# A change to a kernel

A Trainium2 kernel in raw Bass. Each change is traced through the code before it is run; then its result is given, and at the end why.

## The inputs

From the reference program:

~~~python
kernel_name = 'mk_early_fusion_d1_tok_img768_r4_755968'
~~~

The reference program's inputs, by name, type and shape:

~~~text
x: float32 [32, 64, 64, 3]
txt: float32 [32, 32, 192]
L0_tok_W: float32 [768, 192]
L0_tok_b: float32 [192]
L0_tok_pos_emb: float32 [16, 192]
L0_attn_Wq: float32 [192, 192]
L0_attn_bq: float32 [192]
L0_attn_Wk: float32 [192, 192]
L0_attn_bk: float32 [192]
L0_attn_Wv: float32 [192, 192]
L0_attn_bv: float32 [192]
L0_attn_Wo: float32 [192, 192]
L0_attn_bo: float32 [192]
L0_ffn_gate_w: float32 [8, 192]
L0_ffn_w13: float32 [8, 1024, 192]
L0_ffn_w2: float32 [8, 192, 512]
L0_ffn_norm_w: float32 [8, 192]
~~~

## The kernel

This version passes the check below. Parts that the changes do not touch are left out, as marked.

~~~python
from contextlib import ExitStack
import numpy as np
import concourse.bass as bass
from concourse import mybir
F32 = mybir.dt.float32
F32R = mybir.dt.float32r
BF16 = mybir.dt.bfloat16
U32 = mybir.dt.uint32
ALU = mybir.AluOpType
ACT = mybir.ActivationFunctionType
AX = mybir.AxisListType
P = 128
B, IMG, PATCH, CH = 32, 64, 16, 3
NPATCH = (IMG // PATCH) ** 2
PDIM = PATCH * PATCH * CH
PK = PDIM // P
NTXT = 32
S = NPATCH + NTXT
D = 192
D0, D1 = P, D - P
HEADS, HD = 12, 16
N = B * S
HALF = 64
GROUPS = 4
GT = 3
GP = 4
NT = GROUPS * GT
NPAIR = GROUPS * GP
GTOK = GT * P
E, H = 8, 512
MH = H // P
CAP = -(-5 * 2 * N // (4 * E))
CC, CR = 4, CAP // 4
ROW = D + E + 2
W_COL, ID_COL, RMS_COL = D, D + E, D + E + 1
FAR = 1.0e5
LN_EPS, RMS_EPS = 1e-5, 1e-6
assert CAP == 480 and N == 1536 and GTOK == 2 * S * GP
ORDER = [0, 2, 4, 6, 1, 3, 5, 7, 8, 10, 9, 11]
VCOLS = np.concatenate([np.arange(h * HD, (h + 1) * HD) for h in ORDER])
EVEN_ODD = np.concatenate([np.arange(h * HD, (h + 1) * HD) for h in ORDER[0::2] + ORDER[1::2]])
MULTIPLIED = {0: 2, 2: 3, 3: 4, 4: 5, 5: 6, 6: 7, 7: 8, 9: 9, 10: 10, 11: 11}
X_TURNED = {j - 1: t for j, t in MULTIPLIED.items() if t >= GT}
TURNED = {0: 1, **{j + 1: t for j, t in MULTIPLIED.items()}}
PROJECTED = {GP * (t // GT) + t % GT + 3: t for t in range(NT)}
STATISTICS = {1: 1, 4: 2, 7: 3}
ROUTED = {6: 0, 10: 1, 14: 2, 16: 3}
SCATTERED = {7: (0,), 8: (1,), 9: (2,), 11: (3,), 12: (4,), 13: (5,), 15: (6, 7), 16: (8,)}
LATE = 9
HALVED = (E - 1,)
STEPS = [2 * MH if e in HALVED else MH for e in range(E)]
FIRST = [sum(STEPS[:e]) for e in range(E + 1)]
BATCHES = [(0, 1, 2), (3, 4, 5), (6, 7, 8), (9,), (10, 11)]
EXP0, POW0 = 0, E
ONE0, EPS0 = POW0 + 2 * GT, POW0 + 2 * GT + 3
# ... lines 56 to 58 left out
SMALL = SPARE0 + CC
def shape_constants():
# ... lines 61 to 77 left out
    experts = np.tile(np.arange(E, dtype=np.float32), (P, 1))
    small = RMS_EPS / 4
    line = [-0.5] * GT + [0.5] * GT + [1.0, 1.0 + small, 1.0] + [LN_EPS, small * LN_EPS, LN_EPS] + [-1.0] * GT
    power = np.tile(np.array(line, np.float32), (P, 1))
# ... lines 82 to 86 left out
    c["places"] = np.tile(np.arange(CAP, dtype=np.float32), (P, 1))
    return c
def last_tile(j):
    return GT * (j // GP) + min(j % GP, GT - 1)
def pairs_for(t):
    return GP * (t // GT) + t % GT + 2
def part(e, i):
    return slice(i // MH * CAP // 2, (i // MH + 1) * CAP // 2) if e in HALVED else slice(0, CAP)
def build(nc, patches, hinit, posb, tokb, tokw, wqkg, wv, wo, wot, gate, w13, w2, normw,
          rope, mask, small, order, ident, places, out):
    slots = nc.dram_tensor("slots", (E * CAP, ROW), F32, kind="Internal").ap()
    with ExitStack() as ctx:
        def sb(name, shape, dt=F32):
            return ctx.enter_context(nc.sbuf_tensor(name, shape, dt))
        def sem(name):
            return ctx.enter_context(nc.semaphore(name))
# ... lines 103 to 108 left out
        small_sb = sb("small_sb", [P, SMALL])
# ... lines 110 to 137 left out
        zn = blank[0:CR, o0 + 2 * CC * D:o0 + 2 * CC * D + CC * 2 * P].rearrange("p (c d) -> p c d", c=CC)
# ... lines 139 to 143 left out
        zs = keys[0:CR, 0:E * CC * ROW].rearrange("p (e c r) -> p e c r", e=E, c=CC)
        h_all = sb("h_all", [P, NT, D])
# ... lines 146 to 157 left out
        sm = sb("sm", [P, HEADS * S])
        mx = sb("mx", [P, HEADS])
        pr = sb("pr", [P, 2, HEADS, HALF])
        pT = sb("pT", [P, 2, HEADS // 2, P])
        rden = sb("rden", [P, HEADS])
        att = sb("att", [P, 2 * P])
        oT = sb("oT", [P, 2, 2, GTOK])
        st2 = sb("st2", [P, 6])
        mv2 = sb("mv2", [P, GT, 2])
        vp = sb("vp", [P, 2, 3])
        dev2 = sb("dev2", [P, NT, 3])
        rows = sb("rows", [P, NT, ROW])
        first = sb("first", [P, GT])
        late_z = [xn[:, 0, :], xn[:, 1, :], qp[:, 0:2 * P]]
        gx = sb("gx", [P, NT, E])
        lg = sb("lg", [P, NT, E])
        top = sb("top", [P, NT, E])
        choice = sb("choice", [P, NT, E], U32)
        chosen = sb("chosen", [P, GT, 2])
# ... lines 177 to 201 left out
        sc = [ctx.enter_context(nc.psum_tensor(f"scores{i}", [P, 2, 512], F32)) for i in range(2)]
        b4 = ctx.enter_context(nc.psum_tensor("bank4", [P, 512], F32))
        b5 = ctx.enter_context(nc.psum_tensor("bank5", [P, 512], F32))
        b6 = ctx.enter_context(nc.psum_tensor("bank6", [P, 512], F32))
        b7 = ctx.enter_context(nc.psum_tensor("bank7", [P, 512], F32))
        up_bank = [sc[0][:, 0, :], sc[0][:, 1, :], sc[1][:, 0, :], sc[1][:, 1, :]]
        qk_o, attn_o = b4[:, 0:2 * D + E], [b7[:, 0:P], b7[:, P:2 * P]]
        q_o, k_o = sc[1][:, 0, 0:3 * P], sc[1][:, 1, 0:2 * P]
        v_o, x_o = b5[:, 0:D], [b5[:, 0:P], b5[:, P:2 * P]]
        val_o = b6[:, 0:HEADS * (HD + 1)]
        proj_o, gate_o, pos_o = b7[:, 0:D + E], b7[:, 2 * P:3 * P], b6[:, 2 * P:3 * P]
        s_idle = sem("idle_operand_ready")
        s_patch = [sem(f"patches{g}_in") for g in range(GROUPS)]
        s_tokw = sem("tokw_in"); s_posb = sem("posb_in"); s_tokb = sem("tokb_in")
        s_h0 = [sem(f"text{t}_in") for t in range(GT)]; s_h = sem("other_text_in")
        s_ident = sem("ident_in"); s_small = sem("small_in")
        s_wqkg = [sem("wqkg0_in"), sem("wqkg1_in")]
        s_rope = [sem(f"rope_phase{i}_in") for i in range(GT)]
        s_mask = sem("mask_in"); s_order = sem("order_in")
        s_wv = [sem("wv0_in"), sem("wv1_in")]
        s_wo = [sem("wo0_in"), sem("wo1_in")]
# ... lines 223 to 244 left out
        s_vp2 = sem("variance2_ready"); s_pw = sem("rstd2_rms_ready"); s_row = sem("row_ready")
# ... lines 246 to 252 left out
        s_zs = [sem(f"rows_of_expert{e}_in") for e in range(E)]
        s_zn = sem("z_scaled"); s_zt = sem("z_turned"); s_zh = sem("z_high"); s_z = sem("z_ready")
# ... lines 255 to 296 left out
            def load_w13(e):
                at = s_raw[e % 2]
                sp.dma_start(rawa_sb[e % 2], w13[e * D:e * D + P, :]).then_inc(at, 16)
                for lo in (0, D1):
                    sp.dma_start(rawb_sb[e % 2][lo:lo + D1, :], w13[e * D + P:(e + 1) * D, :]).then_inc(at, 16)
            def load_w2(e):
                sp.dma_start(w2_sb[:, e % 2, :, :],
                             w2[e * H:(e + 1) * H, :].rearrange("(m p) d -> p m d", p=P)).then_inc(s_w2[e % 2], 16)
# ... lines 305 to 309 left out
            def residual(lo, hi):
                sp.wait_ge(s_res, hi)
                sp.dma_start(ho[:, lo:hi, :], h_all[:, lo:hi, :]).then_inc(s_h_out, 16)
            residual(0, 6)
            residual(6, 9)
            def gather(e):
                sp.dma_start(zs[:, e, :, :],
                             slots[e * CAP:(e + 1) * CAP, :].rearrange("(c p) r -> p c r", p=CR)).then_inc(s_zs[e], 16)
# ... lines 318 to 332 left out
        def _(pe):
            def stay_warm(n):
                for _ in range(n):
                    pe.matmul(sc[0][:, 0, :], idle_sb[:, 0:P], idle_sb[:, :], start=True, stop=True)
            def patch_product(g, bank):
                for k in range(PK):
                    mm = pe.matmul(bank[:, 0:D], patch_sb[:, k, g * P:(g + 1) * P], tokw_sb[:, k, :],
                                   start=(k == 0), stop=(k == PK - 1))
                mm.then_inc(s_pe_tok, 1)
            def turn_x(t):
                pe.wait_ge(s_xn, t + 1)
                if t >= 1:
                    pe.wait_ge(s_xT, t)
                for n in range(2):
                    mm = pe.transpose(x_o[n], xn[:, t % 2, n * P:(n + 1) * P], ident_sb[:, :])
                mm.then_inc(s_xt, 1)
            def qk_product(t):
                pe.wait_ge(s_xT, t + 1)
                if t >= 1:
                    pe.wait_ge(s_rot, t)
                g, lo = (t // GT) % 2, (t % GT) * P
                pe.matmul(qk_o, xT[:, 0, g, lo:lo + P], wqkg0_sb[:, :], start=True, stop=False)
                pe.matmul(qk_o, xT[0:D1 + 1, 1, g, lo:lo + P], wqkg1_sb[:, :], start=False, stop=True).then_inc(s_qkp, 1)
# ... lines 356 to 368 left out
            def v_product(j):
                pe.wait_ge(s_xT, max([GT] + [t + 1 for i, t in X_TURNED.items() if i <= j]))
                if j >= 1:
                    pe.wait_ge(s_v, 2 * j)
                g, lo = (j // GP) % 2, (j % GP) * 2 * S
                for two in range(2):
                    for n, w in enumerate((wv0_sb, wv1_sb)):
                        for odd in range(2):
                            mm = pe.matmul(v_o[odd * HALF:odd * HALF + S, two * D // 2:(two + 1) * D // 2],
                                           xT[0:(P, D1 + 1)[n], n, g, lo + two * S:lo + (two + 1) * S],
                                           w[:, odd * D // 2:(odd + 1) * D // 2], start=(n == 0), stop=(n == 1))
                mm.then_inc(s_vp, 1)
            def scores(j):
                pe.wait_ge(s_qT, last_tile(j) + 1)
                pe.wait_ge(s_kbd, 4 * (last_tile(j) + 1))
                if j >= 1:
                    pe.wait_ge(s_sh, j)
                bank = sc[0]
                g, at = (j // GP) % 2, (j % GP) * 2 * S
# ... lines 388 to 401 left out
            def turn_probs(j):
                pe.wait_ge(s_exp, j + 1)
                for p in range(HEADS // 2):
                    mm = pe.transpose(sc[1][:, p // 3, (p % 3) * P:(p % 3 + 1) * P],
                                      pr[:, j % 2, 2 * p:2 * p + 2, :].rearrange("p a b -> p (a b)"), ident_sb[:, :])
                    if p % 3 == 2:
                        mm.then_inc(s_pt, 1)
            def values(j):
                pe.wait_ge(s_pT, 2 * (j + 1))
                pe.wait_ge(s_v, 2 * (j + 1))
                if j >= 1:
                    pe.wait_ge(s_att, j)
                if j >= GP + 1:
                    pe.wait_ge(s_posr, 4 if j == NPAIR - 1 else (j - 1) // GP)
                w = 2 * (HD + 1)
                for p in range(HEADS // 2):
                    for two in range(2):
                        lo = two * HALF
                        mm = pe.matmul(val_o[lo:lo + HALF, p * w:(p + 1) * w], pT[:, j % 2, p, lo:lo + HALF],
                                       vbd[:, j % 2, two, p, :, :].rearrange("p a b -> p (a b)"), start=True, stop=True)
                mm.then_inc(s_pv, 1)
            def turn_attention(j):
                pe.wait_ge(s_att, j + 1)
                if j >= 1:
                    pe.wait_ge(s_oT, j)
                for n in range(2):
                    mm = pe.transpose(attn_o[n][:, 0:HALF + S], att[0:HALF + S, n * P:(n + 1) * P], ident_sb[0:HALF + S, 0:HALF + S])
                mm.then_inc(s_ot, 1)
            def project(t):
                pe.wait_ge(s_oT, pairs_for(t))
                if t >= 1:
                    pe.wait_ge(s_lg, t)
                else:
                    pe.wait_ge(s_wogc, 2)
                g, lo = (t // GT) % 2, (t % GT) * P
                pe.matmul(proj_o, oT[:, 0, g, lo:lo + P], wo0_sb[:, :], start=True, stop=False)
                pe.matmul(proj_o, oT[0:D1 + 1, 1, g, lo:lo + P], wo1_sb[:, :], start=False, stop=True).then_inc(s_proj, 1)
            def positions(b, bank):
                pe.wait_ge(s_hots, b + 1)
                if b >= 1:
                    pe.wait_ge(s_posr, b)
                pe.wait_ge(s_att, (5, 9, 13, 15, 16)[b])
                n = len(BATCHES[b])
                at = BATCHES[b][0] % GT
                for i in range(n):
                    for q in range(i):
                        pe.matmul(bank[:, i * E:(i + 1) * E], every_sb[:, :], hots[:, at + q, :], start=(q == 0), stop=False)
                    pe.matmul(bank[:, i * E:(i + 1) * E], before_sb[:, :], hots[:, at + i, :], start=(i == 0), stop=True)
                for q in range(n):
                    mm = pe.matmul(bank[:, n * E:(n + 1) * E], every_sb[:, :], hots[:, at + q, :], start=(q == 0), stop=(q == n - 1))
                mm.then_inc(s_pos, 1)
# ... lines 453 to 482 left out
            for j in range(NPAIR + 2):
# ... lines 484 to 498 left out
                if j >= 2:
                    pe.wait_ge(s_wogc, 2)
                    if any(i < j for i in PROJECTED):
                        pe.wait_ge(s_lg, max(t + 1 for i, t in PROJECTED.items() if i < j))
                    turn_attention(j - 2)
                if j == 0:
# ... lines 505 to 507 left out
                    pe.matmul(gate_o[:, 0:E], mean_sb[:, :], gate_sb[:, 0, :], start=True, stop=False)
                    pe.matmul(gate_o[:, 0:E], mean_sb[0:D1, :], gate_sb[0:D1, 1, :], start=False, stop=True).then_inc(s_gmean, 1)
                if j == 1:
                    for n in range(2):
# ... lines 512 to 519 left out
                    if j >= 1:
                        pe.wait_ge(s_pT, 2 * j)
                    turn_qk(TURNED[j])
                if j in PROJECTED:
                    project(PROJECTED[j])
                if j in X_TURNED:
                    pe.wait_ge(s_v, 2 * j)
                    turn_x(X_TURNED[j])
                if j in ROUTED:
                    positions(ROUTED[j], pos_o)
            def turn(e):
                pe.wait_ge(s_zn, e + 1)
                if e >= 1:
                    pe.wait_ge(s_z, 2 * e)
                for n, bank in enumerate((b4, b5)):
                    for c in range(CC):
                        mm = pe.transpose(bank[:, c * CR:(c + 1) * CR], zn[:, c, n * P:(n + 1) * P],
                                          ident_sb[0:CR, 0:CR])
                    mm.then_inc(s_zt, 1)
# ... lines 539 to 557 left out
            def down(e, c, parts):
                par = e % 2
                o = (b6, b7)[c // 2][0:CR, (c % 2) * D:(c % 2 + 1) * D]
                if e == E - 1:
                    o = (b6, b7, b4, b5)[c][0:CR, 0:D]
                if c < 2 and parts[0] == 0:
                    pe.wait_ge(s_w2[par], 16 * (e // 2 + 1))
                if len(parts) == MH and e in HALVED:
                    pe.wait_ge(s_hT, FIRST[e] + MH)
                for m in parts:
                    mm = pe.matmul(o, hT[:, m, c * CR:(c + 1) * CR], w2_sb[:, par, m, :], start=(m == 0), stop=(m == MH - 1))
                return mm
            def expert(e):
# ... lines 571 to 588 left out
                if e not in HALVED:
                    if e >= 1:
                        pe.wait_ge(s_yw, CC * (e - 1) + 2)
                    down(e, 0, (0, 1, 2))
                    if e >= 1:
                        pe.wait_ge(s_yw, CC * e)
                    down(e, 2, (0, 1, 2))
                    pe.wait_ge(s_hT, FIRST[e + 1])
# ... lines 597 to 602 left out
                elif e + 1 < E:
                    pe.wait_ge(s_yw, CC * e)
                    down(e, 2, (0, 1, 2))
                    pe.wait_ge(s_hT, FIRST[e + 1])
# ... lines 607 to 614 left out
            def late_product(t):
                pe.wait_ge(s_latez, t - LATE + 1)
                pe.wait_ge(s_onehot, t - LATE + 1)
                for n, bank in enumerate((b4, b5)):
                    mm = pe.matmul(bank[:, 0:CAP], late_z[t - LATE][:, n * P:(n + 1) * P], late_hot[:, t - LATE, :],
                                   start=(t == LATE), stop=(t == NT - 1))
                    if t == NT - 1:
                        mm.then_inc(s_zt, 1)
            stay_warm(2)
            pe.wait_ge(s_v, 2 * NPAIR)
            late_product(9)
            stay_warm(6)
            positions(4, pos_o)
            stay_warm(4)
            late_product(10)
            pe.wait_ge(s_zn, 1)
            for n, bank in enumerate((b4, b5)):
                for c in range(CC):
                    pe.matmul(bank[:, c * CR:(c + 1) * CR], zn[:, c, n * P:(n + 1) * P], ident_sb[0:CR, 0:CR],
                              start=False, stop=False)
            late_product(11)
            for e in range(E):
                expert(e)
        @block.scalar
        def _(act):
            act.dma_start(h_all[:, 0, :], hinit[:, 0, :]).then_inc(s_h0[0], 16)
            act.dma_start(posb_sb[:, :], posb).then_inc(s_posb, 16)
            act.dma_start(tokb_sb[:, :], tokb).then_inc(s_tokb, 16)
            act.dma_start(ident_sb[:, :], ident).then_inc(s_ident, 16)
            act.dma_start(small_sb[:, :], small).then_inc(s_small, 16)
            act.dma_start(mask_sb[:, :], mask).then_inc(s_mask, 16)
            for t in range(1, GT):
                act.dma_start(h_all[:, t, :], hinit[:, t, :]).then_inc(s_h0[t], 16)
            act.dma_start(gate_sb[:, 0, :], gate[0:P, :]).then_inc(s_gatew[0], 16)
            act.dma_start(gate_sb[0:D1, 1, :], gate[P:D, :]).then_inc(s_gatew[1], 16)
            act.dma_start(orderf_sb[:, :], order).then_inc(s_order, 16)
            def copy_x(t):
                g, lo = (t // GT) % 2, (t % GT) * P
                act.wait_ge(s_xt, t + 1)
                act.copy(xT[:, :, g, lo:lo + P], b5[:, 0:2 * P].rearrange("p (n k) -> p n k", n=2)).then_inc(s_xT, 1)
            def copy_q(t):
                g, lo = (t // GT) % 2, (t % GT) * P
                act.wait_ge(s_qt, t + 1)
                act.copy(qT[:, g, :, lo:lo + P], q_o.rearrange("p (n k) -> p n k", n=3)).then_inc(s_qT, 1)
            def copy_k(t):
                g, lo = (t // GT) % 2, (t % GT) * P
                act.wait_ge(s_kt, t + 1)
                for n in range(4):
                    act.copy(kbd[32 * n:32 * n + 32, g, :, n, lo:lo + P],
                             k_o[32 * n:32 * n + 32, :].rearrange("p (b k) -> p b k", b=2)).then_inc(s_kbd, 1)
            def copy_v(j):
                act.wait_ge(s_vp, j + 1)
                if j >= 2:
                    act.wait_ge(s_pv, j - 1)
                for odd in range(2):
                    lo = odd * HALF
                    act.copy(vbd[lo:lo + S, j % 2, :, :, odd, 0:HD],
                             v_o[lo:lo + S, :].rearrange("p (a b d) -> p a b d", a=2, d=HD)).then_inc(s_v, 1)
            def exponent(j):
                act.wait_ge(s_sh, j + 1)
                if j >= 2:
                    act.wait_ge(s_pt, 2 * (j - 1))
                act.activation(pr[:, j % 2, :, 0:S], sm[:, :].rearrange("p (h k) -> p h k", k=S), ACT.Exp,
                               scale=HD ** -0.5).then_inc(s_exp, 1)
            def copy_probs(j):
                if j >= 2:
                    act.wait_ge(s_pv, j - 1)
                for r in range(2):
                    act.wait_ge(s_pt, 2 * j + r + 1)
                    act.copy(pT[:, j % 2, 3 * r:3 * r + 3, :].rearrange("p a b -> p (a b)"),
                             sc[1][:, r, 0:3 * P]).then_inc(s_pT, 1)
            def copy_attention(j):
                g, lo = (j // GP) % 2, (j % GP) * 2 * S
                act.wait_ge(s_ot, j + 1)
                act.copy(oT[:, :, g, lo:lo + 2 * S].rearrange("p n (a b) -> p n a b", a=2),
                         b7[:, 0:2 * P].rearrange("p (n a b) -> p n a b", n=2, a=2)[:, :, :, 0:S]).then_inc(s_oT, 1)
            def weight(b):
                n, at = len(BATCHES[b]), BATCHES[b][0] % GT
                act.wait_ge(s_gap, b + 1)
                act.activation(ratio[:, at:at + n], gapd[:, at:at + n], ACT.Exp).then_inc(s_ratio, 1)
            def split_high(e, n):
                par = e % 2
                if n == 0:
                    act.wait_ge(s_raw[par], 48 * (e // 2 + 1))
                if e >= 2 and n == 0:
                    act.wait_ge(s_up, FIRST[e - 1])
                act.copy((wah, wbh)[n][:, par, :], (rawa_sb, rawb_sb)[n][par]).then_inc(s_wh, 1)
# ... lines 702 to 707 left out
            for j in range(NPAIR + 2):
# ... lines 709 to 718 left out
                    for n, w in enumerate((P, D1 + 1)):
                        act.wait_ge(s_wo[n], 16)
                        act.wait_ge(s_wog, 1)
                        act.copy((wo0_sb, wo1_sb)[n][:, D:D + E], gate_o[0:w, n * E:(n + 1) * E]).then_inc(s_wogc, 1)
                if j in X_TURNED:
                    copy_x(X_TURNED[j])
                if j in TURNED:
                    copy_k(TURNED[j])
                    copy_q(TURNED[j])
                if j in ROUTED:
                    weight(ROUTED[j])
                if 12 <= j < 16:
                    split_high(*divmod(j - 12, 2))
                if j == NPAIR + 1:
                    weight(4)
            def prepare(e):
                par = e % 2
                act.wait_ge(s_zt, 2 * e + 1)
                if e >= 2:
                    act.wait_ge(s_up, FIRST[e - 1])
                act.mul(z0h[:, par, :], b4[:, 0:CAP], nw0_sb[:, e:e + 1]).then_inc(s_zh, 1)
                act.wait_ge(s_zt, 2 * e + 2)
                act.mul(z1[:, par, :], b5[:, 0:CAP], nw1_sb[:, e:e + 1]).then_inc(s_zh, 1)
            def weigh_x(e):
                act.wait_ge(s_zs[e], 16 if e else 32)
                if e >= 2:
                    act.wait_ge(s_add, 64 * (e - 1))
                for c in range(CC):
                    ins = act.mul(yw[e % 2][:, c, :], zs[:, e, c, 0:D], zs[:, e, c, W_COL + e:W_COL + e + 1])
                ins.then_inc(s_xw, 1)
            for n in range(3):
                act.wait_ge(s_nw[n], 16)
            prepare(0)
            for e in range(E):
                for i in range(STEPS[e]):
                    some = part(e, i)
                    act.wait_ge(s_up, FIRST[e] + i + 1)
                    if e >= 1 or i >= 2:
                        act.wait_ge(s_hT, FIRST[e] + i - 1)
                    act.activation(sg[:, i % 2, some], up_bank[2 * (i % 2)][:, some], ACT.Silu).then_inc(s_silu, 1)
                    if 1 <= e < E - 1 and i < 2:
                        split_high(e + 1, i)
# ... lines 761 to 765 left out
        def _(dve):
# ... lines 767 to 788 left out
            def patch_tokens(g, bank):
                dve.wait_ge(s_pe_tok, g + 1)
                dve.tensor_tensor(ptok_sb[:, g, :], bank[:, 0:D], posb_sb[:, :], ALU.add).then_inc(s_ptok, 1)
# ... lines 792 to 806 left out
            def norm1(t):
                if t >= 2:
                    dve.wait_ge(s_xt, t - 1)
                if t >= GT:
                    dve.wait_ge(s_rstd1, GT + t // GT)
                dve.tensor_scalar(xn[:, t % 2, 0:D], h_all[:, t, :], mv[:, t:t + 1, 0], dev1[:, 0, t:t + 1],
                                  ALU.subtract, ALU.mult).then_inc(s_xn, 1)
            def rotate(t):
                i = t % GT
                dve.wait_ge(s_qkp, t + 1)
                if t < GT:
                    dve.wait_ge(s_rope[i], 16)
                if t >= 1:
                    dve.wait_ge(s_k, t)
                    dve.wait_ge(s_q, t)
                dve.tensor_scalar(gx[:, t, :], qk_o[:, 2 * D:2 * D + E], dev1[:, 1, t:t + 1], None, ALU.mult)
                q2 = qk_o[:, 0:2 * D]
                cos = rope_sb[:, i, 0, :].unsqueeze(1).to_broadcast([P, 2, D])
                dve.tensor_tensor(rc[:, :].rearrange("p (a d) -> p a d", a=2), q2.rearrange("p (a d) -> p a d", a=2),
                                  cos, ALU.mult)
                pairs = q2.rearrange("p (a n two) -> p a n two", a=2, two=2)
                rs4 = rs[:, :].rearrange("p (a n two) -> p a n two", a=2, two=2)
                sin = rope_sb[:, i, 1, :].rearrange("p (n two) -> p n two", two=2)
                for k in range(2):
                    ins = dve.tensor_tensor(rs4[:, :, :, k], pairs[:, :, :, 1 - k],
                                            sin[:, :, k].unsqueeze(1).to_broadcast([P, 2, D // 2]), ALU.mult)
                ins.then_inc(s_rot, 1)
            def shift(j):
                dve.wait_ge(s_sc, j + 1)
                if j >= 1:
                    dve.wait_ge(s_exp, j)
                both = sc[0][:, :, :].rearrange("p a c -> p (a c)")
                three = both[:, 0:768].rearrange("p (g c) -> p g c", c=256)[:, :, 0:4 * S]
                four = three.rearrange("p g (h k) -> p g h k", k=S)
                dve.tensor_reduce(mx[:, :].rearrange("p (g h) -> p g h", g=3), four, AX.X, ALU.max).then_inc(s_mx, 1)
                dve.wait_ge(s_mx, j + 1)
                dve.tensor_tensor(sm[:, :].rearrange("p (g h k) -> p g h k", g=3, k=S), four,
                                  mx[:, :].rearrange("p (g h) -> p g h", g=3).unsqueeze(3).to_broadcast([P, 3, 4, S]),
                                  ALU.subtract).then_inc(s_sh, 1)
            def divide(j):
                dve.wait_ge(s_pv, j + 1)
                o4 = val_o.rearrange("p (h d) -> p h d", h=HEADS)
                dve.reciprocal(rden[:, :], o4[:, :, HD]).then_inc(s_den, 1)
                dve.wait_ge(s_den, j + 1)
                if j >= 1:
                    dve.wait_ge(s_ot, j)
                dve.tensor_tensor(att[:, 0:D].rearrange("p (h d) -> p h d", h=HEADS), o4[:, :, 0:HD],
                                  rden[:, :].unsqueeze(2).to_broadcast([P, HEADS, HD]),
                                  ALU.mult).then_inc(s_att, 1)
            steps = [0]
            def link(ins):
                steps[0] += 1
                ins.then_inc(sC, 1)
                dve.wait_ge(sC, steps[0])
            def residual(t):
                dve.wait_ge(s_proj, t + 1)
                ht = h_all[:, t, :]
                dve.tensor_tensor(ht, proj_o[:, 0:D], ht, ALU.add).then_inc(s_res, 1)
                dve.tensor_tensor(lg[:, t, :], proj_o[:, D:D + E], gx[:, t, :], ALU.add).then_inc(s_lg, 1)
                dve.wait_ge(s_res, t + 1)
                link(dve.bn_stats(st2[:, :], ht))
                link(dve.bn_aggr(mv2[:, t % GT, :], st2[:, :]))
                dve.scalar_tensor_tensor(vp[:, t % 2, :], small_sb[:, ONE0:ONE0 + 3], mv2[:, t % GT, 1:2],
                                         small_sb[:, EPS0:EPS0 + 3], ALU.mult, ALU.add).then_inc(s_vp2, 1)
                dve.wait_ge(s_lg, t + 1)
                dve.max(top[:, t, :], lg[:, t, :]).then_inc(s_top, 1)
                dve.wait_ge(s_top, t + 1)
                dve.max_index(choice[:, t, :], top[:, t, :], lg[:, t, :]).then_inc(s_choice, 1)
            def norm2(t):
                dve.wait_ge(s_pw, t + 1)
                dve.tensor_scalar(rows[:, t, 0:D], h_all[:, t, :], mv2[:, t % GT, 0:1], dev2[:, t, 0:1],
                                  ALU.subtract, ALU.mult).then_inc(s_row, 1)
            def late_rows(t):
                dve.wait_ge(s_pw, t + 1)
                z, mean, scale = late_z[t - LATE], mv2[:, t % GT, 0:1], dev2[:, t, 1:2]
                dve.tensor_scalar(z[:, 0:P], h_all[:, t, 0:P], mean, scale, ALU.subtract, ALU.mult)
                dve.tensor_scalar(z[:, P:2 * P].rearrange("p (two d) -> p two d", two=2),
                                  h_all[:, t, P:D].unsqueeze(1).to_broadcast([P, 2, D1]), mean, scale,
                                  ALU.subtract, ALU.mult).then_inc(s_latez, 1)
            def route(b):
                tiles = BATCHES[b]
                n, lo, hi = len(tiles), tiles[0], tiles[-1] + 1
                some = slice(lo % GT, lo % GT + n)
                if b >= 1:
                    dve.wait_ge(s_slot, min(b, 3))
                    dve.wait_ge(s_weights, min(b, 3))
                dve.wait_ge(s_choice, hi)
                link(dve.tensor_copy(chosen[:, some, :], choice[:, lo:hi, 0:2]))
                ex = small_sb[:, EXP0:EXP0 + E].unsqueeze(1).to_broadcast([P, 2 * n, E])
                link(dve.tensor_tensor(hot[:, some, :, :].rearrange("p a b e -> p (a b) e"), ex,
                                       chosen[:, some, :].rearrange("p a b -> p (a b)").unsqueeze(2).to_broadcast([P, 2 * n, E]),
                                       ALU.is_equal))
                dve.tensor_tensor(hots[:, some, :], hot[:, some, 0, :], hot[:, some, 1, :], ALU.add).then_inc(s_hots, 1)
            def gap(b):
                tiles = BATCHES[b]
                n, lo, hi = len(tiles), tiles[0], tiles[-1] + 1
                some = slice(lo % GT, lo % GT + n)
                link(dve.tensor_tensor(gapd[:, some], top[:, lo:hi, 1], top[:, lo:hi, 0], ALU.subtract))
                dve.wait_ge(s_pw, hi)
                dve.tensor_tensor(gapd[:, some], gapd[:, some], dev2[:, lo:hi, 0], ALU.mult).then_inc(s_gap, 1)
            def assign(b, bank):
                tiles = BATCHES[b]
                n, lo, hi = len(tiles), tiles[0], tiles[-1] + 1
                some = slice(lo % GT, lo % GT + n)
                dve.wait_ge(s_pos, b + 1)
                link(dve.tensor_tensor(pos[:, 0:n, :], bank[:, 0:n * E].rearrange("p (a e) -> p a e", e=E),
                                       count[:, :].unsqueeze(1).to_broadcast([P, n, E]), ALU.add))
                dve.tensor_tensor(count[:, :], bank[:, n * E:(n + 1) * E], count[:, :], ALU.add).then_inc(s_posr, 1)
                link(dve.tensor_tensor(posk[:, 0:n, :, :], hot[:, some, :, :],
                                       pos[:, 0:n, :].unsqueeze(2).to_broadcast([P, n, 2, E]), ALU.mult))
                link(dve.tensor_reduce(pk[:, 0:2 * n], posk[:, 0:n, :, :].rearrange("p a b e -> p (a b) e"), AX.X, ALU.add))
                dve.scalar_tensor_tensor(base[:, 0:2 * n], chosen[:, some, :].rearrange("p a b -> p (a b)"), float(CAP),
                                         pk[:, 0:2 * n], ALU.mult, ALU.add)
                link(dve.tensor_scalar(over[:, 0:2 * n], pk[:, 0:2 * n], float(CAP), FAR, ALU.is_ge, ALU.mult))
                dve.tensor_tensor(slot[:, 2 * lo:2 * hi], over[:, 0:2 * n], base[:, 0:2 * n], ALU.add).then_inc(s_slot, 1)
                if lo >= LATE:
                    dve.wait_ge(s_places, 16)
                    dve.wait_ge(s_slot, b + 1)
                    link(dve.tensor_reduce(first[:, some], slot[:, 2 * lo:2 * hi].rearrange("p (a k) -> p a k", k=2), AX.X, ALU.min))
                    for t in tiles:
                        i = t - LATE
                        dve.tensor_scalar(late_hot[:, i, :], places_sb, first[:, i:i + 1], None, ALU.is_equal).then_inc(s_onehot, 1)
            def split_rest(e, n):
                par = e % 2
                dve.wait_ge(s_wh, 2 * e + n + 1)
                if n == 0:
                    dve.tensor_tensor(wal[:, par, :], rawa_sb[par], wah[:, par, :].bitcast(F32), ALU.subtract).then_inc(s_wl, 1)
                else:
                    dve.tensor_tensor(wbl[:, par, :], rawb_sb[par], wbh[:, par, :].bitcast(F32), ALU.subtract).then_inc(s_wl, 1)
            def scale(e):
                dve.wait_ge(s_zs[e], 16)
                if e >= 1:
                    dve.wait_ge(s_zt, 2 * e)
                if e >= 1:
                    dve.tensor_copy(tok[:, e, :], zs[:, e, :, ID_COL]).then_inc(s_tok, 1)
                rms = zs[:, e, :, RMS_COL:RMS_COL + 1]
                dve.tensor_tensor(zn[:, :, 0:D], zs[:, e, :, 0:D], rms.to_broadcast([CR, CC, D]), ALU.mult)
                dve.tensor_tensor(zn[:, :, D:2 * P], zs[:, e, :, D0:D], rms.to_broadcast([CR, CC, D1]),
                                  ALU.mult).then_inc(s_zn, 1)
            patch_tokens(0, b7)
            for t in range(GT):
# ... lines 948 to 966 left out
            for j in range(NPAIR + 2):
# ... lines 968 to 971 left out
                if j < NPAIR:
                    shift(j)
                if j == 0:
                    dve.wait_ge(s_gmean, 1)
                    for n in range(2):
                        w = (P, D1)[n]
                        dve.tensor_tensor(gatec_sb[0:w, n, :], gate_sb[0:w, n, :], gate_o[0:w, 0:E], ALU.subtract).then_inc(s_gatec, 1)
                    dve.wait_ge(s_order, 16)
                    dve.tensor_copy(before_sb[:, :], orderf_sb[:, :])
                if j - 2 in PROJECTED:
                    norm2(PROJECTED[j - 2])
                if j in ROUTED:
                    route(ROUTED[j])
                    gap(ROUTED[j])
                if j in STATISTICS:
                    g = STATISTICS[j]
                    if g == 1:
                        dve.wait_ge(s_ptok_in, 16 * (GTOK // S))
                    statistics(range(GT * g, GT * (g + 1)), GT + g - 1)
                if j in X_TURNED:
                    norm1(X_TURNED[j])
                if j in MULTIPLIED:
                    rotate(MULTIPLIED[j])
                if j in ROUTED:
                    assign(ROUTED[j], pos_o)
                if 13 <= j < 17:
                    split_rest(*divmod(j - 13, 2))
                if j == NPAIR:
                    late_rows(9)
            late_rows(10)
            residual(11)
            route(4)
            scale(0)
            late_rows(11)
            assign(4, pos_o)
            gap(4)
            norm2(10)
            norm2(11)
            def z_rest(e):
                par = e % 2
                dve.wait_ge(s_zh, 2 * e + 1)
                dve.scalar_tensor_tensor(z0l[:, par, :], b4[:, 0:CAP], nw0_sb[:, e:e + 1],
                                         z0h[:, par, :].bitcast(F32), ALU.mult, ALU.subtract).then_inc(s_z, 1)
                dve.wait_ge(s_zh, 2 * e + 2)
                low = z1[D1:P, par, :]
                dve.scalar_tensor_tensor(low, b5[D1:P, 0:CAP], nw1_sb[D1:P, e:e + 1],
                                         low.bitcast(F32), ALU.mult, ALU.subtract).then_inc(s_z, 1)
            def weigh(e, c):
                o = (b6, b7)[c // 2][0:CR, (c % 2) * D:(c % 2 + 1) * D]
                if e == E - 1:
                    o = (b6, b7, b4, b5)[c][0:CR, 0:D]
                    dve.wait_ge(s_down, 2 * e + c + 1)
                elif c % 2 == 0:
                    dve.wait_ge(s_down, 2 * e + c // 2 + 1)
                dve.scalar_tensor_tensor(yw[e % 2][:, c, :], o, zs[:, e, c, W_COL + e:W_COL + e + 1], yw[e % 2][:, c, :],
                                         ALU.mult, ALU.add).then_inc(s_yw, 1)
            z_rest(0)
            for e in range(E):
                more = e + 1 < E
                for i in range(STEPS[e]):
# ... lines 1032 to 1035 left out
                    dve.tensor_tensor(hT[:, i % MH, some], sg[:, i % 2, some], up_bank[2 * (i % 2) + 1][:, some],
                                      ALU.mult).then_inc(s_hT, 1)
                    if more and i == (0 if e else MH - 1):
                        scale(e + 1)
# ... lines 1040 to 1047 left out
                if e == 0:
                    dve.wait_ge(s_zs[0], 32)
                    dve.tensor_copy(tok[:, e, :], zs[:, e, :, ID_COL]).then_inc(s_tok, 1)
                dve.wait_ge(s_xw, e + 1)
                for c in range(2 if e in HALVED else 0, CC):
                    weigh(e, c)
        @block.gpsimd
        def _(pool):
            pool.memset(keys[:, 0:4 * 4 * GTOK], 0.0).then_inc(s_kzero, 1)
            def rstd(tiles, n):
                lo, hi = tiles[0], tiles[-1] + 1
                pool.wait_ge(s_var1, n + 1)
                pool.tensor_tensor(dev1[:, :, lo:hi], ve1[:, :, lo:hi],
                                   small_sb[:, POW0:POW0 + 2 * GT].rearrange("p (a b) -> p a b", a=2)[:, :, 0:hi - lo],
                                   ALU.pow).then_inc(s_rstd1, 1)
            def rotated(t):
                pool.wait_ge(s_rot, t + 1)
                if t >= 1:
                    pool.wait_ge(s_kt, t)
                pool.tensor_tensor(kk[:, 0:D], rc[:, D:2 * D], rs[:, D:2 * D], ALU.add)
                pool.tensor_tensor(kk[:, D:2 * P], rc[:, D + D0:2 * D], rs[:, D + D0:2 * D], ALU.add).then_inc(s_k, 1)
                if t >= 1:
                    pool.wait_ge(s_qt, t)
                def four(x):
                    return x[:, 0:P].rearrange("p (j par d) -> p par j d", par=2, d=HD)
                def two(x):
                    return x[:, P:D].rearrange("p (j par d) -> p par j d", par=2, d=HD)
                pool.tensor_tensor(qp[:, 0:288].rearrange("p (par x) -> p par x", x=144)[:, :, 0:P].rearrange(
                    "p par (j x) -> p par j x", x=32)[:, :, :, 0:HD], four(rc), four(rs), ALU.add)
                pool.tensor_tensor(qp[:, 256:416].rearrange("p (par x) -> p par x", x=80)[:, :, 0:64].rearrange(
                    "p par (j x) -> p par j x", x=32)[:, :, :, 0:HD], two(rc), two(rs), ALU.add).then_inc(s_q, 1)
            def power2(t):
                pool.wait_ge(s_vp2, t + 1)
                pool.tensor_tensor(dev2[:, t, :], vp[:, t % 2, :], small_sb[:, POW0 + GT - 2:POW0 + GT + 1],
                                   ALU.pow).then_inc(s_pw, 1)
                pool.wait_ge(s_pw, t + 1)
                pool.tensor_tensor(rows[:, t, RMS_COL:RMS_COL + 1], dev2[:, t, 1:2], dev2[:, t, 2:3], ALU.mult).then_inc(s_rms, 1)
            def weights(b):
                tiles = BATCHES[b]
                n, lo, hi = len(tiles), tiles[0], tiles[-1] + 1
                some = slice(lo % GT, lo % GT + n)
                pool.wait_ge(s_hots, b + 1)
                pool.wait_ge(s_ratio, b + 1)
                pool.tensor_scalar(total[:, some], ratio[:, some], 1.0, None, ALU.add).then_inc(s_share, 1)
                pool.wait_ge(s_share, 4 * b + 1)
                pool.tensor_tensor(wts[:, some, 0], total[:, some], small_sb[:, NEG0:NEG0 + n], ALU.pow).then_inc(s_share, 1)
                pool.wait_ge(s_share, 4 * b + 2)
                pool.tensor_tensor(wts[:, some, 1], wts[:, some, 0], ratio[:, some], ALU.mult).then_inc(s_share, 1)
                pool.wait_ge(s_share, 4 * b + 3)
                pool.tensor_tensor(wk[:, some, :, :], hot[:, some, :, :],
                                   wts[:, some, :].unsqueeze(3).to_broadcast([P, n, 2, E]), ALU.mult).then_inc(s_share, 1)
                pool.wait_ge(s_share, 4 * b + 4)
                pool.tensor_tensor(rows[:, lo:hi, W_COL:W_COL + E], wk[:, some, 0, :], wk[:, some, 1, :],
                                   ALU.add).then_inc(s_weights, 1)
            def scatter(t):
                pool.wait_ge(s_slot, [t in tiles for tiles in BATCHES].index(True) + 1)
                pool.wait_ge(s_weights, [t in tiles for tiles in BATCHES].index(True) + 1)
                pool.wait_ge(s_rms, t + 1)
                pool.wait_ge(s_row, t + 1)
                for k in range(2):
                    pool.indirect_dma_start(
                        out=slots, out_offset=bass.IndirectOffsetOnAxis(ap=slot[:, 2 * t + k:2 * t + k + 1], axis=0),
                        in_=rows[:, t, :], in_offset=None,
                        bounds_check=E * CAP - 1, oob_is_err=False).then_inc(s_late if t >= LATE else s_disp, 16)
            pool.wait_ge(s_small, 16)
            pool.memset(zero_sb, 0.0).then_inc(s_zeroed, 1)
            pool.wait_ge(s_zeroed, 1)
            pool.tensor_copy(zero_sb[:, :, ID_COL], small_sb[0:CR, SPARE0:SPARE0 + CC]).then_inc(s_zero, 1)
            for t in range(GT):
                rstd((t,), t)
            pool.tensor_copy(rows[:, :, ID_COL], small_sb[:, IDS0:IDS0 + NT]).then_inc(s_ids, 1)
            rotated(0)
            rotated(1)
            pool.wait_ge(s_ids, 1)
            for j in range(NPAIR + 2):
                if j == GP:
                    pool.wait_ge(s_cleared, 16)
                for t in SCATTERED.get(j, ()):
                    scatter(t)
                if j - 1 in PROJECTED:
                    power2(PROJECTED[j - 1])
                if j in STATISTICS:
                    g = STATISTICS[j]
                    rstd(range(GT * g, GT * (g + 1)), GT + g - 1)
                if j in MULTIPLIED:
                    rotated(MULTIPLIED[j])
                if j in ROUTED:
                    weights(ROUTED[j])
            power2(11)
            weights(4)
            pool.wait_ge(s_zs[0], 16)
            for t in range(LATE, NT):
                scatter(t)
            pool.wait_ge(s_h_out, 64)
            for e in range(E):
                pool.wait_ge(s_tok, e + 1 if e >= 2 else 2)
                if e >= 1:
                    pool.wait_ge(s_add, 64 * e)
                for c in range(CC):
                    pool.wait_ge(s_yw, CC * e + c + 1)
                    pool.indirect_dma_start(
                        out=out, out_offset=bass.IndirectOffsetOnAxis(ap=tok[:, e, c:c + 1], axis=0),
# ... lines 1150 to 1152 left out
_INS = ["patches", "hinit", "posb", "tokb", "tokw", "wqkg", "wv", "wo", "wot", "gate", "w13", "w2", "normw",
        "rope", "mask", "small", "order", "ident", "places"]
def kernel(x, txt, L0_tok_W, L0_tok_b, L0_tok_pos_emb, L0_attn_Wq, L0_attn_bq, L0_attn_Wk, L0_attn_bk,
# ... lines 1156 to 1164 left out
    arrays = {
        "patches": flat.transpose(1, 0, 2),
        "hinit": hinit.reshape(NT, P, D).transpose(1, 0, 2),
        "posb": np.tile(a["L0_tok_pos_emb"], (P // NPATCH, 1)),
        "tokb": np.tile(a["L0_tok_b"][None, :], (P, 1)),
# ... lines 1170 to 1184 left out
    for name in _INS:
        arr = np.ascontiguousarray(arrays[name])
        feeds[f"in_{name}"] = arr
        args.append(nc.dram_tensor(f"in_{name}", arr.shape, mybir.dt.from_np(arr.dtype), kind="ExternalInput").ap())
    args.append(nc.dram_tensor("out_rows", (N + CAP, D), F32, kind="ExternalOutput").ap())
# ... lines 1190 to 1193 left out
~~~

## The check

Each version is built for the chip and then run in the instruction-level simulator with its race detector on. The run must end, and the outputs must be finite and agree with the reference within bounds. A version can fail by a data race, a semaphore race, a deadlock, NaN or inf, wrong values, a read of memory that it has not written, or a refusal by the build. The simulator fills memory that was never written with NaN and refuses most reads of bytes that still belong to an earlier tile. The race detector takes semaphore waits and drains, with what follows from them, as order. Queue order serves between TensorE's matmuls and transposes, except in the row-tile case below; on another engine it does not order a compute instruction's write after an earlier compute instruction's read, whatever the distance. It also counts as data races, when nothing orders them, two engines on one PSUM bank and 32-partition quadrant, reads included; two matmuls from different row tiles of one tiling mode into one bank and quadrant; and two Pool instructions in which different Q7 cores both read or both write the same 16 partitions, the cores being counted from each operand's start partition. A wait on an engine's compute instruction covers its earlier compute instructions. Most reads of SBUF or PSUM bytes last written under another tensor's name are refused, padding included.

## Change 1, to the kernel above

~~~diff
--- before.py
+++ after.py
@@ -210,6 +210,7 @@
         v_o, x_o = b5[:, 0:D], [b5[:, 0:P], b5[:, P:2 * P]]
         val_o = b6[:, 0:HEADS * (HD + 1)]
         proj_o, gate_o, pos_o = b7[:, 0:D + E], b7[:, 2 * P:3 * P], b6[:, 2 * P:3 * P]
+        late_pos = sc[0][:, 1, 0:P]
         s_idle = sem("idle_operand_ready")
         s_patch = [sem(f"patches{g}_in") for g in range(GROUPS)]
         s_tokw = sem("tokw_in"); s_posb = sem("posb_in"); s_tokb = sem("tokb_in")
@@ -412,7 +413,7 @@
                 if j >= 1:
                     pe.wait_ge(s_att, j)
                 if j >= GP + 1:
-                    pe.wait_ge(s_posr, 4 if j == NPAIR - 1 else (j - 1) // GP)
+                    pe.wait_ge(s_posr, (j - 1) // GP)
                 w = 2 * (HD + 1)
                 for p in range(HEADS // 2):
                     for two in range(2):
@@ -440,7 +441,10 @@
                 pe.wait_ge(s_hots, b + 1)
                 if b >= 1:
                     pe.wait_ge(s_posr, b)
-                pe.wait_ge(s_att, (5, 9, 13, 15, 16)[b])
+                if b < 3:
+                    pe.wait_ge(s_att, GP * b + 5)
+                else:
+                    pe.wait_ge(s_sh, NPAIR)
                 n = len(BATCHES[b])
                 at = BATCHES[b][0] % GT
                 for i in range(n):
@@ -526,7 +530,7 @@
                     pe.wait_ge(s_v, 2 * j)
                     turn_x(X_TURNED[j])
                 if j in ROUTED:
-                    positions(ROUTED[j], pos_o)
+                    positions(ROUTED[j], pos_o if j < NPAIR else late_pos)
             def turn(e):
                 pe.wait_ge(s_zn, e + 1)
                 if e >= 1:
@@ -624,7 +628,7 @@
             pe.wait_ge(s_v, 2 * NPAIR)
             late_product(9)
             stay_warm(6)
-            positions(4, pos_o)
+            positions(4, late_pos)
             stay_warm(4)
             late_product(10)
             pe.wait_ge(s_zn, 1)
@@ -725,12 +729,10 @@
                 if j in TURNED:
                     copy_k(TURNED[j])
                     copy_q(TURNED[j])
-                if j in ROUTED:
+                if j in ROUTED and j < NPAIR:
                     weight(ROUTED[j])
-                if 12 <= j < 16:
-                    split_high(*divmod(j - 12, 2))
-                if j == NPAIR + 1:
-                    weight(4)
+                if 11 <= j < 15:
+                    split_high(*divmod(j - 11, 2))
             def prepare(e):
                 par = e % 2
                 act.wait_ge(s_zt, 2 * e + 1)
@@ -748,6 +750,14 @@
                 ins.then_inc(s_xw, 1)
             for n in range(3):
                 act.wait_ge(s_nw[n], 16)
+            act.wait_ge(s_zs[0], 16)
+            for c in range(CC):
+                rms = zs[:, 0, c, RMS_COL:RMS_COL + 1]
+                act.mul(zn[:, c, 0:D], zs[:, 0, c, 0:D], rms)
+                ins = act.mul(zn[:, c, D:2 * P], zs[:, 0, c, D0:D], rms)
+            ins.then_inc(s_zn, 1)
+            weight(3)
+            weight(4)
             prepare(0)
             for e in range(E):
                 for i in range(STEPS[e]):
@@ -978,11 +988,12 @@
                         dve.tensor_tensor(gatec_sb[0:w, n, :], gate_sb[0:w, n, :], gate_o[0:w, 0:E], ALU.subtract).then_inc(s_gatec, 1)
                     dve.wait_ge(s_order, 16)
                     dve.tensor_copy(before_sb[:, :], orderf_sb[:, :])
-                if j - 2 in PROJECTED:
+                if j - 2 in PROJECTED and j <= NPAIR:
                     norm2(PROJECTED[j - 2])
                 if j in ROUTED:
                     route(ROUTED[j])
-                    gap(ROUTED[j])
+                    if j < NPAIR:
+                        gap(ROUTED[j])
                 if j in STATISTICS:
                     g = STATISTICS[j]
                     if g == 1:
@@ -992,19 +1003,18 @@
                     norm1(X_TURNED[j])
                 if j in MULTIPLIED:
                     rotate(MULTIPLIED[j])
-                if j in ROUTED:
+                if j in ROUTED and j < NPAIR:
                     assign(ROUTED[j], pos_o)
-                if 13 <= j < 17:
-                    split_rest(*divmod(j - 13, 2))
-                if j == NPAIR:
-                    late_rows(9)
-            late_rows(10)
+                if 12 <= j < 16:
+                    split_rest(*divmod(j - 12, 2))
+            assign(3, late_pos)
             residual(11)
             route(4)
-            scale(0)
             late_rows(11)
-            assign(4, pos_o)
+            assign(4, late_pos)
+            gap(3)
             gap(4)
+            norm2(9)
             norm2(10)
             norm2(11)
             def z_rest(e):
@@ -1082,6 +1092,12 @@
                                    ALU.pow).then_inc(s_pw, 1)
                 pool.wait_ge(s_pw, t + 1)
                 pool.tensor_tensor(rows[:, t, RMS_COL:RMS_COL + 1], dev2[:, t, 1:2], dev2[:, t, 2:3], ALU.mult).then_inc(s_rms, 1)
+            def late_rows(t):
+                z, mean, scale = late_z[t - LATE], mv2[:, t % GT, 0:1], dev2[:, t, 1:2]
+                pool.tensor_scalar(z[:, 0:P], h_all[:, t, 0:P], mean, scale, ALU.subtract, ALU.mult)
+                pool.tensor_scalar(z[:, P:2 * P].rearrange("p (two d) -> p two d", two=2),
+                                  h_all[:, t, P:D].unsqueeze(1).to_broadcast([P, 2, D1]), mean, scale,
+                                  ALU.subtract, ALU.mult).then_inc(s_latez, 1)
             def weights(b):
                 tiles = BATCHES[b]
                 n, lo, hi = len(tiles), tiles[0], tiles[-1] + 1
@@ -1131,9 +1147,13 @@
                     rstd(range(GT * g, GT * (g + 1)), GT + g - 1)
                 if j in MULTIPLIED:
                     rotated(MULTIPLIED[j])
-                if j in ROUTED:
+                if j in ROUTED and j < NPAIR:
                     weights(ROUTED[j])
+                if j == NPAIR:
+                    late_rows(9)
+            late_rows(10)
             power2(11)
+            weights(3)
             weights(4)
             pool.wait_ge(s_zs[0], 16)
             for t in range(LATE, NT):
~~~

### Trace

1. The hunks in order.
 - `late_pos = sc[0][:, 1, 0:P]` names a view of a scores bank, also `up_bank[1]`.
 - `values`: the `s_posr` wait for j=15 falls from 4 to 3.
 - `positions`: b<3 waits `s_att` 5/9/13; b=3,4 wait `s_sh` 16.
 - Batches 3 and 4 go to `late_pos`.
 - ACT: `weight(3)`, `weight(4)` leave the loop; `split_high` runs at j=11..14.
 - ACT: the expert 0 `zn` scaling arrives, incrementing `s_zn`.
 - DVE: `norm2(9)`, `gap(3)`, `assign(3)` leave the loop; `split_rest` runs at 12..15; `late_rows(9)`, `late_rows(10)` and `scale(0)` go.
 - Pool: `late_rows` for 9 and 10; `weights(3)` moves to the tail.

2. Does `values(15)` still find b6 free? `turn_attention(j - 2)` and the old counts put `values(j-2)` in trip j (its exact call line is left out). `positions(0)`, (1), (2) run in trips 6, 10, 14 after `s_att` 5, 9, 13, the old values. `values(5)` waits posr 1, `values(13)` 12//4=3, `values(15)` 14//4=3. Batch 3 no longer writes b6, so batch 2 is the last batch there. Closed.

3. Is `late_pos` free? `shift(15)` is the last scores reader and increments `s_sh` to 16; `pe.wait_ge(s_sh, NPAIR)` covers it. `stay_warm` writes `sc[0][:, 0, :]`, the other bank, while DVE reads bank 1. `positions(4)` waits `s_posr` 4, whose increment follows both bank reads of `assign(3)`. `expert(0)` writes `up_bank[1]` after `late_product(11)` on the PE, which waits `s_onehot` 3, after the bank reads of `assign(4)`. Closed. Every group starts with `start=True` and groups are sequential, so the written bits are sound.

4. Pool `late_rows(9)`: who wrote its inputs? `power2(9)` in trip 16 waits `s_vp2` 10, which covers `mv2` and `h_all`, then waits `s_pw` 10, which covers `dev2`. Its target `xn[:, 0, :]` was last read by `turn_x(10)`. Pool's `rotated(11)` waited `s_rot` 12, behind `s_qkp` 12, behind `s_xT` 12. That covers both xn slots. All operands are SBUF, so GpSimd may take them, and all start at partition 0.

5. Can `s_latez` be met by different increments? Pool gives 1 and 2, DVE `late_rows(11)` gives 3. DVE waits `s_pw` 12, from `power2(11)`, which follows `late_rows(10)` on Pool; a wait on an engine's compute instruction covers its earlier compute instructions. The order is fixed.

6. Is the ACT scaling of `zn` ordered against the second gather into `zs[:, 0]`? That gather must follow the late scatters, which wait `s_weights` 4 and 5; `weights(3)` waits `s_ratio` 4, issued on ACT after the `zn` reads. Ordered. The DVE `scale(1)` waits `s_zt` 2, from `late_product(11)`, which is behind `s_zn` 1. Also ordered. Whether `blank` has other late users is in left-out lines.

7. Deadlock? ACT waits `s_zs[0]` 16, which needs the scatters up to tile 8 at Pool trip 16, before any moved wait. DVE `assign(3)` needs PE trip 16. `gap(3)` needs `power2(9)`, `weight(3)` needs `gap(3)`, `weights(3)` needs `weight(3)`; no edge returns. The DMA waits behind the gather and `s_raw` are left out. No printed cycle.

8. The removed DVE blocks carried waits: `gap(3)` at j=16 had `dve.wait_ge(s_pw, hi)` with hi=10; `late_rows(9)` waited `s_pw` 10; `norm2(9)` at j=17 waited `s_pw` 10; `late_rows(10)` waited 11. All stood before `residual(11)`. Which buffer relied on them? `vp` has two slots: `residual(t)` writes `vp[:, t % 2, :]`, `power2(t)` on Pool reads it. The write for t needs `power2(t-2)` to have finished, so `s_pw` at least t-1.
 - t=2: `residual(2)` comes in trip 6; `norm2(0)` in trip 5 waited `s_pw` 1. Covered.
 - t=10: trip 17; `norm2(8)` at j=15 waited `s_pw` 9. Covered.
 - t=11: slot 1, last read by `power2(9)`; needs `s_pw` 10. After the change, the last DVE `s_pw` wait before it is that 9.

9. Does another path bring `power2(9)` to DVE before `residual(11)`? In trip 17 DVE takes `divide(15)` (`s_pv`, `s_den`, `s_ot`) and `residual(10)` (`s_proj`, `s_res`, `s_lg`, `s_top`, `sC`). `assign(3)` takes `s_pos` 4, `s_places`, `s_slot` 4. `residual(11)` takes `s_proj` 12. None is incremented by Pool.
 Through the PE: `project(11)` waits `s_oT` 16 and `s_lg` 11; `positions(3)` waits `s_hots`, `s_posr`, `s_sh`. The first PE wait on late Pool work is `s_latez` 1 in `late_product(9)`, after `project(11)`. Through ACT: `copy_attention(15)` waits `s_ot`, and no printed ACT wait there concerns Pool. `route(3)` waits `s_weights` 3, from Pool trip 14, before `power2(9)` in trip 16. The input load behind `s_places` is left out; even a dependence on the scatter of tile 8 would precede `power2(9)`. No path.

10. Slot check: 9 % 2 = 1 and 11 % 2 = 1, the same three floats per partition. Pool reads `vp[:, 1, :]` in `power2(9)`; DVE writes it by `scalar_tensor_tensor` in `residual(11)`. Per the Trainium skill's overview, engines run independently and are ordered only through semaphores. This is an unordered write after read.

11. The remaining moves. `gapd` slot 0 is rewritten by `gap(3)` after `s_weights` 3, behind `s_ratio` 3, so ACT's old read is covered. `ratio` slot 0 follows `s_gap` 4. `hot` slots 1 and 2 are behind `s_weights` 3. `s_row` counts 10, 11, 12 in order. `split_rest` at j=12 meets `s_wh` 1 from ACT trip 11; earlier aliases of those weight buffers are left out.

12. Weighing: banks, `s_latez`, `s_zn` and the second gather close. The fault that stands is the `vp` slot 1 overwrite, unordered because the DVE `s_pw` 10 waits now follow `residual(11)`. In time `power2(9)` probably runs long before, so values would likely be right, but between these two the race detector takes only semaphore waits and drains, with what follows from them, as order. The forecast is a data race between `power2(9)` and `residual(11)`.

Verdict before the run: it fails with a data race (chance of passing: 8 in 100).

### Result

The version failed with a data race.

~~~text
RaceCondition: Single-core race (core 0)
WRITE(vp) without proper synchronization with prior op READ(vp) which is Pool instruction #115, but this WRITE is only synchronized with Pool instructions through #108.
Prior Instruction I-3868 :  PL TensorTensor wait:S[variance2_ready]>=10 out=[dt.float32@dev2_set+27:[[36, 128], [1, 3]]] in=[dt.float32@vp_set+3:[[6, 128], [1, 3]], dt.float32@small_sb_set+9:[[39, 128], [1, 3]]] op=AluOpType.pow  update:S[rstd2_rms_ready]++1
Current Instruction I-3325 : DVE TensorScalarPtr wait:S[vector_step_C]>=52 out=[dt.float32@vp_set+3:[[6, 128], [1, 3]]] in=[dt.float32@small_sb_set+14:[[39, 128], [1, 3]], dt.float32@mv2_set+5:[[6, 128], [1, 1]], dt.float32@small_sb_set+17:[[39, 128], [1, 3]]] op0=AluOpType.mult reverse0=False op1=AluOpType.add reverse1=False apply_transpose=False is_tensor_scalar_addr=False is_scalar_tensor_tensor=True is_tensor_tensor_scan=False negate_second_output=False  update:S[variance2_ready]++1
~~~

## Trying a fix

Steps 8 to 10 found it: I-3868 is `power2(9)` on Pool (#115), I-3325 is the `vp` write of `residual(11)` on DVE, ordered only through Pool #108. Moving `gap(3)` and `norm2(9)` set it off. `residual` itself must wait for the reader two tiles back.

~~~diff
--- before.py
+++ after.py
@@ -877,4 +877,6 @@
                 link(dve.bn_stats(st2[:, :], ht))
                 link(dve.bn_aggr(mv2[:, t % GT, :], st2[:, :]))
+                if t >= 2:
+                    dve.wait_ge(s_pw, t - 1)
                 dve.scalar_tensor_tensor(vp[:, t % 2, :], small_sb[:, ONE0:ONE0 + 3], mv2[:, t % GT, 1:2],
                                          small_sb[:, EPS0:EPS0 + 3], ALU.mult, ALU.add).then_inc(s_vp2, 1)
~~~

For t=11 the wait is `s_pw` 10, which `power2(9)` raises once its read of `vp` slot 1 is done; every earlier reuse gets the same rule. Pool reaches `power2(9)` in trip 16, needing only `residual(9)` and work before it, so no cycle appears. The remaining risk is a second race hidden behind this one, likeliest around the ACT writes to `zn`, whose storage in `blank` has left-out neighbours. Chance of passing: 80 in 100.

The patched version passed the check.

The run confirms the cause and bears out that the patch closes the race; it was not run on a chip. It cures the fault: only t=11 gains order, since printed `norm2` waits already cover smaller t, if the left-out calls of `residual` in the loop stand in the trips that step 8 gives them. Given up is the freedom of `residual(11)` to write ahead of `power2(9)`. "Moving `gap(3)` and `norm2(9)` set it off" is incomplete: DVE also lost both `late_rows` waits. The `blank` worry guessed at left-out lines.

## Why change 1 failed

The deciding rule, from the check, is that only semaphore waits and drains, with what follows from them, order the engines here. A DVE write to a slot that Pool has read therefore needs a wait that puts it after that read, directly or through other waits.

In the original, `gap(3)`, `late_rows(9)` and `norm2(9)` each made DVE wait `s_pw` 10, and `late_rows(10)` waited 11, all before `residual(11)`. Any one of them protected the slot.

The overview skill page says engines run independently and synchronize only through semaphores. A chip whose Pool fell behind could therefore read tile 11's variances for tile 9; how often was not measured.

The trace in hindsight. Steps 8 to 10 decided it, and they hold: removed `s_pw` waits, no other path, then the slot arithmetic. Steps 6 and 7 leaned on left-out lines (`blank`, the gathers and loads), and steps 8 and 9 on the unseen call of `residual(10)`. The patched version adds only a DVE wait to the failing one, so its run shows that the moved batch 3, the ACT scaling and the Pool `late_rows` pass the check together with that wait.

To carry over. When consumer calls move later or to another engine, list the semaphore waits that leave with them and check every later access, on that engine or on one ordered through it, that relied on those waits, here the write of `vp` against `s_pw`.
